# A change to a kernel

A Trainium2 kernel in Tile for eight cores. Each change is traced through the code before it is run; then its result is given, and at the end why.

## The inputs

From the reference program:

~~~python
kernel_name = 'mk_flamingo_gated_d1_seqx_r8_34ac9a'
~~~

The reference program's inputs, by name, type and shape, before any split over the cores:

~~~text
x: bfloat16 [16, 128, 256]
ctx_2048: bfloat16 [16, 128, 256]
g_xattn: bfloat16 [1]
g_ffn: bfloat16 [1]
L0_xattn_ssm_kernel: bfloat16 [16, 256]
L0_xattn_D: bfloat16 [16]
L0_ffn_w_norm: bfloat16 [256]
L0_ffn_w_router: bfloat16 [256, 32]
L0_ffn_w_gate: bfloat16 [32, 256, 176]
L0_ffn_w_up: bfloat16 [32, 256, 176]
L0_ffn_w_down: bfloat16 [32, 176, 256]
L0_ffn_sw_gate: bfloat16 [256, 704]
L0_ffn_sw_up: bfloat16 [256, 704]
L0_ffn_sw_down: bfloat16 [704, 256]
L0_ffn_w_shared_gate: bfloat16 [256, 1]
~~~

## The kernel

This version passes the check below.

~~~python
from concourse import mybir, bass
from concourse.masks import make_identity
BF = mybir.dt.bfloat16
F32 = mybir.dt.float32
F16 = mybir.dt.float16
U16 = mybir.dt.uint16
U8 = mybir.dt.uint8
I32 = mybir.dt.int32
ALU = mybir.AluOpType
ACT = mybir.ActivationFunctionType
ALL = ("core_a", "core_b", "hbm")
FT = [(0, 128), (128, 128), (256, 128), (384, 128), (512, 128), (640, 64)]
def bc(a, dim, n):
    shp = list(a.shape)
    shp[dim] = n
    return a.broadcast_to(shp)
def input_shard_spec():
    return {
        "x": (None, ALL, None),
        "ctx_2048": (None, ALL, None),
        "L0_xattn_ssm_kernel": (ALL, None),
        "L0_xattn_D": (ALL,),
        "L0_ffn_w_gate": (ALL, None, None),
        "L0_ffn_w_up": (ALL, None, None),
        "L0_ffn_w_down": (ALL, None, None),
    }
def kernel(tc, ins, outs):
    nc = tc.nc
    out = outs[0]
    G = [list(range(8))]
    pid = nc.partition_id()
    def kernel(sb, cp, psum_mm, psum_tr, psum_acc, every, mall, yall, fin):
        v, s, g, te, sy = nc.vector, nc.scalar, nc.gpsimd, nc.tensor, nc.sync
        def T(shape, dt=BF, name=None, pool=sb):
            return pool.tile(shape, dt, name=name)
        def mm(name="mm"):
            return psum_mm.tile([128, 512], F32, name=name, tag="mm")
        def tr(shape, dt, name="tr"):
            return psum_tr.tile(shape, dt, name=name, tag="tr")
        def acc(name="acc"):
            return psum_acc.tile([128, 512], F32, name=name, tag="acc")
        rows = lambda a, t: a[:, :, :].rearrange("b r l -> (b r) l")[t * 128:(t + 1) * 128, :]
        rows2 = lambda a: a[:, :, :].rearrange("b r l -> (b r) l").rearrange("(t p) l -> p t l", t=2)
        kp = nc.dram_tensor("kp", [2, 384], BF)
        ka = kp.ap()
        ctx_sb = T([128, 2, 256], name="ctx_sb")
        x_sb = T([128, 2, 256], name="x_sb")
        wz = T([128, 512], name="wz")
        Dsb = T([128, 2], name="Dsb")
        gg = T([128, 2], name="gg")
        Tk = T([128, 2, 256], name="Tk")
        wr = T([128, 2, 33], name="wr")
        wn = T([128, 2], name="wn")
        swg = T([128, 2, 704], name="swg")
        swu = T([128, 2, 704], name="swu")
        swd = T([128, 6, 256], name="swd")
        wg = T([128, 4, 2, 176], name="wg")
        wu = T([128, 4, 2, 176], name="wu")
        wd = T([88, 4, 2, 256], name="wd")
        dum = T([128, 2], F32, name="dum")
        sy.dma_start(out=ctx_sb[:], in_=rows2(ins["ctx_2048"]))
        s.dma_start(out=ka[:, 128:384], in_=ins["L0_xattn_ssm_kernel"][:, :])
        zer = T([2, 128], name="zer")
        v.memset(zer[:], 0.0)
        sy.dma_start(out=x_sb[:], in_=rows2(ins["x"]))
        sy.dma_start(out=ka[:, 0:128], in_=zer[:])
        sy.dma_start(out=Dsb[:], in_=bc(ins["L0_xattn_D"][:].unsqueeze(0), 0, 128))
        sy.dma_start(out=gg[:, 0:1], in_=bc(ins["g_xattn"][:].unsqueeze(0), 0, 128))
        sy.dma_start(out=gg[:, 1:2], in_=bc(ins["g_ffn"][:].unsqueeze(0), 0, 128))
        sy.dma_start(out=Tk[:], in_=bass.AP(tensor=ka.tensor, offset=ka.offset + 1, ap=[[1, 128], [384, 2], [1, 256]]))
        sy.dma_start(out=wr[:, :, 0:32], in_=ins["L0_ffn_w_router"][:, :].rearrange("(k p) e -> p k e", k=2))
        sy.dma_start(out=wr[:, :, 32:33], in_=ins["L0_ffn_w_shared_gate"][:, :].rearrange("(k p) e -> p k e", k=2))
        sy.dma_start(out=wn[:], in_=ins["L0_ffn_w_norm"][:].rearrange("(k p) -> p k", k=2))
        sy.dma_start(out=swg[:], in_=ins["L0_ffn_sw_gate"][:, :].rearrange("(k p) f -> p k f", k=2))
        sy.dma_start(out=swu[:], in_=ins["L0_ffn_sw_up"][:, :].rearrange("(k p) f -> p k f", k=2))
        sd = ins["L0_ffn_sw_down"]
        sy.dma_start(out=swd[:, 0:5, :], in_=sd[0:640, :].rearrange("(k p) d -> p k d", k=5))
        sy.dma_start(out=swd[0:64, 5, :], in_=sd[640:704, :])
        sy.dma_start(out=wg[:], in_=ins["L0_ffn_w_gate"][:, :, :].rearrange("e (k p) f -> p e k f", k=2))
        sy.dma_start(out=wu[:], in_=ins["L0_ffn_w_up"][:, :, :].rearrange("e (k p) f -> p e k f", k=2))
        sy.dma_start(out=wd[:], in_=ins["L0_ffn_w_down"][:, :, :].rearrange("e (k p) d -> p e k d", k=2))
        v.memset(dum[:], 0.0)
        v.memset(wz[:], 0.0)
        s.activation(dum[:], dum[:], ACT.Tanh)
        ident = T([128, 128], name="ident")
        make_identity(nc, ident[:])
        id32 = T([128, 128], F32, name="id32")
        id16 = T([128, 128], F16, name="id16")
        mhalf = T([128, 2], F32, name="mhalf")
        ones = T([128, 128], name="ones")
        TR = T([128, 128], name="TR")
        Z = T([128, 240], name="Z")
        anti = T([128, 128], name="anti")
        av32 = T([128, 128], F32, name="av32")
        sel = lambda o, i, pat, base, cm: g.affine_select(out=o, in_=i, pattern=pat, compare_op=ALU.is_ge, fill=0.0, base=base, channel_multiplier=cm)
        v.memset(ones[:], 1.0)
        v.memset(av32[:], 1.0 / 256)
        v.memset(anti[:], 0.0)
        v.memset(mhalf[:], -0.5)
        v.tensor_copy(id32[:], ident[:])
        v.tensor_copy(id16[:], ident[:])
        g.affine_select(out=anti[:], in_=anti[:], compare_op=ALU.not_equal, fill=1.0, base=-127, pattern=[[1, 128]], channel_multiplier=1)
        iota16 = T([128, 128, 14], name="iota16")
        g.iota(iota16[:], pattern=[[1, 128], [0, 14]], base=1, channel_multiplier=0, allow_small_or_imprecise_dtypes=True)
        iop = T([128, 1], F32, name="iop")
        g.iota(iop[:], pattern=[[0, 1]], base=1, channel_multiplier=1, allow_small_or_imprecise_dtypes=True)
        rst = T([128, 4, 16], name="rst")
        v.memset(rst[:], 1.0)
        v.memset(rst[:, :, 0:1], 0.0)
        v.memset(Z[:, 0:112], 0.0)
        v.memset(Z[:, 128:240], 1.0)
        def warm(n):
            w = mm("wps")
            for i in range(n):
                te.matmul(w[:], wz[:, 0:128], wz[:], start=True, stop=True)
        warm(4)
        tg = T([128, 2], F32, name="tg")
        crev = T([128, 2, 256], name="crev")
        ca = T([128, 2, 256], name="ca")
        cb = T([128, 2, 256], name="cb")
        kab = [[T([128, 2, 16, 16], name=f"k{w}_{t}") for t in range(2)] for w in range(3)]
        kT2, ka2, kb2 = kab
        for t in range(2):
            c0 = ctx_sb[:, t, 127:128]
            rv = bass.AP(tensor=c0.tensor, offset=c0.offset, ap=[list(c0.ap[0]), [128, 2], [-1, 128]])
            v.tensor_copy(crev[:, t].rearrange("p (a c) -> p a c", a=2), rv)
        v.tensor_scalar(ca[:].bitcast(U16), crev[:].bitcast(U16), 0xFFE0, None, ALU.bitwise_and)
        v.tensor_tensor(cb[:], crev[:], ca[:], ALU.subtract)
        for n, (t, w) in enumerate(((0, 0), (0, 1), (0, 2), (1, 0), (1, 2), (1, 1))):
            pool_, tag_ = ((psum_tr, "tr"), (psum_tr, "tr"), (psum_acc, "acc"), (psum_acc, "acc"), (psum_mm, "mm"), (psum_mm, "mm"))[n]
            pk = pool_.tile([128, 256], BF, name="kT", tag=tag_)
            for lb in range(2):
                te.transpose(pk[:, lb * 128:(lb + 1) * 128], (crev, ca, cb)[w][:, t, lb * 128:(lb + 1) * 128], ident[:])
            src = bc(pk[:].rearrange("p (b j) -> p b j", j=8).unsqueeze(2), 2, 2)
            s.activation(kab[w][t][:].rearrange("p l b (u j) -> p (l b) u j", u=2), src, ACT.Copy, scale=0.25)
            if n == 2:
                s.activation(tg[:], gg[:], ACT.Tanh)
        warm(9)
        st = T([128, 2, 6], F32, name="st")
        mv = T([128, 2, 2], F32, name="mv")
        rt = T([128, 2], F32, name="rt")
        AD = T([128, 2, 128], F16, name="AD")
        for t in range(2):
            v.bn_stats(st[:, t, :], x_sb[:, t, :])
        for t in range(2):
            v.bn_aggr(mv[:, t, :], st[:, t, :])
        v.tensor_scalar(rt[:], mv[:, :, 1], 1e-5, None, ALU.add)
        g.tensor_scalar(AD[:, 0, :], anti[:], Dsb[:, 0:1], None, ALU.mult)
        g.tensor_tensor(rt[:], rt[:], mhalf[:], ALU.pow)
        g.tensor_scalar(AD[:, 1, :], anti[:], Dsb[:, 1:2], None, ALU.mult)
        kv = [[[T([128, 16, 8, 8], F16, name=f"kv{t}{lb}{w}") for w in range(2)] for lb in range(2)] for t in range(2)]
        def mkkv(eng, t, lb, w):
            in0 = bc(kT2[t][:, lb, :, 0:8].unsqueeze(2), 2, 8)
            b0 = (ka2, kb2)[w][t][:, lb, :, 0:8]
            in1 = bass.AP(tensor=b0.tensor, offset=b0.offset, ap=[list(b0.ap[0]), [16, 16], [1, 8], [1, 8]])
            eng.tensor_tensor(kv[t][lb][w][:], in0, in1, ALU.mult)
        TA = T([128, 2, 128], F16, name="TA")
        q = [T([128, 256], F32, name=f"q{t}") for t in range(2)]
        qT2 = [T([128, 2, 16, 16], F32, name=f"qT2_{t}") for t in range(2)]
        pq = [None, None]
        def mkqn(t):
            s.activation(q[t][:], x_sb[:, t, :], ACT.Identity, scale=rt[:, t:t + 1], bias=qb[:, t:t + 1])
        def mkq(t):
            pq[t] = tr([128, 256], F32, "qT")
            for lb in range(2):
                te.transpose(pq[t][:, lb * 128:(lb + 1) * 128], q[t][:, lb * 128:(lb + 1) * 128], id32[:])
            src = bc(pq[t][:].rearrange("p (b j) -> p b j", j=8).unsqueeze(2), 2, 2)
            s.copy(qT2[t][:].rearrange("p l b (u j) -> p (l b) u j", u=2), src)
        qb = T([128, 2], F32, name="qb")
        wnf = T([128, 2], F32, name="wnf")
        mkkv(v, 0, 0, 0)
        mkkv(v, 0, 0, 1)
        v.tensor_scalar(rt[:], rt[:], tg[:, 0:1], 16.0, ALU.mult, ALU.mult)
        v.scalar_tensor_tensor(qb[:], mv[:, :, 0], -1.0, rt[:], ALU.mult, ALU.mult)
        v.tensor_tensor(TA[:], Tk[:, :, 0:128], AD[:], ALU.add)
        mkqn(0)
        mkkv(g, 1, 0, 1)
        mkkv(g, 1, 1, 1)
        mkkv(v, 0, 1, 0)
        mkkv(v, 0, 1, 1)
        mkkv(v, 1, 0, 0)
        v.tensor_scalar(wnf[:], wn[:], (1 + 1e-6) ** -0.5, None, ALU.mult)
        x1T = [acc(f"x1T{t}") for t in range(2)]
        prod = [[T([128, 8, 128], F32, name=f"prod{t}{lo}") for lo in range(2)] for t in range(2)]
        pad = [[T([128, 4, 128], F32, name=f"pad{t}{lo}") for lo in range(2)] for t in range(2)]
        Cs = {}
        def cmm(t, lo, h):
            Cs[t, lo, h] = C = mm("C")
            kvh = lambda lb, w: kv[t][lb][w][:].rearrange("p (b h) d j -> p b h (d j)", h=2)[:, :, h, :]
            Cv = C[:].rearrange("p (b c) -> p b c", b=8)
            terms = [(TA[:, h, :], lo, w) for w in range(2)]
            if lo == 1:
                terms = [(Tk[:, h, 128:256], 0, w) for w in range(2)] + terms
            for i, (st_, lb, w) in enumerate(terms):
                te.matmul(Cv, st_, kvh(lb, w), start=(i == 0), stop=(i == len(terms) - 1))
        def cprod(t, lo, h):
            C = Cs[t, lo, h]
            b0 = qT2[t][:, lo, h, 0:8]
            qv = bass.AP(tensor=b0.tensor, offset=b0.offset, ap=[list(b0.ap[0]), [32, 8], [1, 8], [1, 8]])
            pv = prod[t][lo][:].rearrange("p d (b h j) -> p b h d j", b=8, h=2)[:, :, h]
            v.tensor_tensor(pv, C[:].rearrange("p (b d j) -> p b d j", b=8, d=8), qv, ALU.mult)
        def conv(t, lo, h):
            cmm(t, lo, h)
            cprod(t, lo, h)
        def fold(eng, t, lo, h):
            hv = lambda a: a.rearrange("p d (b h j) -> p d b h j", b=8, h=2)[:, :, :, h]
            eng.tensor_tensor(hv(pad[t][lo][:]), hv(prod[t][lo][:, 0:4]), hv(prod[t][lo][:, 4:8]), ALU.add)
        def fold2(eng, t, lo):
            eng.tensor_tensor(pad[t][lo][:, 0:2], pad[t][lo][:, 0:2], pad[t][lo][:, 2:4], ALU.add)
        def dsum(t, lo):
            if lo == 0:
                for k in range(2):
                    te.matmul(x1T[t][:, k * 128:(k + 1) * 128], x_sb[:, t, k * 128:(k + 1) * 128], ident[:], start=(k == 0), stop=False)
            nd = 4 if (t, lo) == (0, 1) else 2
            for d in range(nd):
                te.matmul(x1T[t][:, lo * 128:(lo + 1) * 128], id32[:], pad[t][lo][:, d, :], start=False, stop=(d == nd - 1 and lo == 1))
        wr32 = T([128, 2, 33], F32, name="wr32")
        wrc = T([128, 2, 33], F32, name="wrc")
        cmm(0, 0, 0)
        mkq(0)
        mkqn(1)
        cmm(0, 0, 1)
        cprod(0, 0, 0)
        fold(g, 0, 0, 0)
        cprod(0, 0, 1)
        fold(g, 0, 0, 1)
        fold2(g, 0, 0)
        mkq(1)
        for k in range(2):
            s.activation(wr32[:, k, :], wr[:, k, :], ACT.Copy, scale=wnf[:, k:k + 1])
        mkkv(v, 1, 1, 0)
        conv(0, 1, 0)
        fold(g, 0, 1, 0)
        conv(0, 1, 1)
        fold(g, 0, 1, 1)
        conv(1, 0, 0)
        fold(g, 1, 0, 0)
        conv(1, 0, 1)
        fold(g, 1, 0, 1)
        fold2(g, 1, 0)
        conv(1, 1, 0)
        conv(1, 1, 1)
        fold(v, 1, 1, 0)
        fold(v, 1, 1, 1)
        fold2(v, 1, 1)
        dsum(0, 0)
        dsum(0, 1)
        wm = tr([128, 512], F32, "wm")
        for k in range(2):
            te.matmul(wm[:, 0:33], av32[:], wr32[:, k, :], start=(k == 0), stop=(k == 1))
        v.tensor_tensor(wrc[:], wr32[:], bc(wm[:, 0:33].unsqueeze(1), 1, 2), ALU.subtract)
        sel(TR[:], ones[:], [[1, 128]], 0, -1)
        v.tensor_copy(Z[:, 112:128], TR[:, bass.ds(pid * 16, 16)])
        x1s = [T([128, 256], F32, name=f"x1s{t}") for t in range(2)]
        xT = [T([128, 256], F32, name=f"xT{t}") for t in range(2)]
        lg = [None, None]
        st2 = T([128, 2, 6], F32, name="st2")
        mv2 = T([128, 2, 2], F32, name="mv2")
        rr = [T([128, 1], F32, name=f"rr{t}") for t in range(2)]
        xh = [T([128, 256], F16, name=f"xh{t}") for t in range(2)]
        m8 = [T([128, 8], F32, name=f"m8_{t}") for t in range(2)]
        nm = [T([128, 1], F32, name=f"nm{t}") for t in range(2)]
        mask = [T([128, 32], name=f"mask{t}") for t in range(2)]
        rp = T([128, 2, 32], F32, name="rp")
        lgs = [T([128, 1], F32, name=f"lgs{t}") for t in range(2)]
        x1 = [None, None]
        def xback(t):
            x1[t] = mm("x1")
            for k in range(2):
                te.transpose(x1[t][:, k * 128:(k + 1) * 128], xT[t][:, k * 128:(k + 1) * 128], id32[:])
        def logits(t):
            lg[t] = tr([128, 512], F32, "lg")
            for k in range(2):
                te.matmul(lg[t][:, 0:33], xT[t][:, k * 128:(k + 1) * 128], wrc[:, k, :], start=(k == 0), stop=(k == 1))
        def stats(t):
            v.bn_stats(st2[:, t, :], x1[t][:, 0:256])
            v.bn_aggr(mv2[:, t, :], st2[:, t, :])
            v.tensor_scalar(rr[t][:], mv2[:, t, 1:2], 1e-11 / (1 + 1e-6), None, ALU.add)
            g.tensor_tensor(rr[t][:], rr[t][:], mhalf[:, 0:1], ALU.pow)
            g.tensor_scalar(nm[t][:], m8[t][:, 0:1], rr[t][:, 0:1], -1.0, ALU.mult, ALU.mult)
        def bcast(dst, src, sem):
            inc = cp.remote_dma_broadcast_einops(dst[:], src[:], remote_sem=cp.sems[sem], repeat="R (b r) l -> S (R r) b l", sizes={"b": 8, "r": 16})
            cp.wait_inc(cp.sems[sem], inc, acquire=[dst[:]])
        def topk(t):
            l32 = lg[t][:, 0:32]
            v.max(m8[t][:], l32)
            v.memset(m8[t][:, 4:8], 3.0e38)
            v.match_replace(rp[:, t, :], m8[t][:], l32, 3.2e38)
            v.tensor_scalar(mask[t][:], rp[:, t, :], 3.1e38, None, ALU.is_ge)
        def norm(t):
            v.tensor_scalar(xh[t][:], x1[t][:, 0:256], mv2[:, t, 0:1], rr[t][:, 0:1], ALU.subtract, ALU.mult)
        ex = T([128, 2, 32], F32, name="ex")
        es = T([128, 2], F32, name="es")
        gs = T([128, 2], F32, name="gs")
        px = [None, None]
        xnT = [T([128, 2, 128], F16, name=f"xnT{t}") for t in range(2)]
        def expo(t):
            s.activation(ex[:, t, :], lg[t][:, 0:32], ACT.Exp, scale=rr[t][:, 0:1], bias=nm[t][:, 0:1], accum_out=es[:, t:t + 1])
            s.copy(lgs[t][:], lg[t][:, 32:33])
        def xntr(t):
            px[t] = psum_acc.tile([128, 2, 128], F16, name="xnTp", tag="acc")
            for k in range(2):
                te.transpose(px[t][:, k, :], xh[t][:, k * 128:(k + 1) * 128], id16[:])
        hs = [[T([128, 2, 128], name=f"hs{t}{fp}") for fp in range(3)] for t in range(2)]
        gu = {}
        def up(t, fp):
            gu[t, fp] = G_ = mm("gu")
            for i in range(2):
                f0, fs = FT[fp * 2 + i]
                for w, wt_ in enumerate((swg, swu)):
                    o = (w * 2 + i) * 128
                    for k in range(2):
                        te.matmul(G_[0:fs, o:o + 128], wt_[:, k, f0:f0 + fs], xnT[t][:, k, :], start=(k == 0), stop=(k == 1))
        def act(t, fp):
            G_ = gu[t, fp]
            sg = sb.tile([128, 256], BF, name="sg", tag="sg", bufs=3)
            hv = hs[t][fp][:].rearrange("p i c -> p (i c)")
            for r0, r1, c1 in ([(0, 128, 256)] if fp < 2 else [(0, 64, 256), (64, 128, 128)]):
                s.activation(sg[r0:r1, 0:c1], G_[r0:r1, 0:c1], ACT.Silu)
            for r0, r1, c1 in ([(0, 128, 256)] if fp < 2 else [(0, 64, 256), (64, 128, 128)]):
                v.tensor_tensor(hv[r0:r1, 0:c1], G_[r0:r1, 256:256 + c1], sg[r0:r1, 0:c1], ALU.mult)
        s.copy(xT[0][:], x1T[0][:, 0:256])
        dsum(1, 0)
        dsum(1, 1)
        s.copy(xT[1][:], x1T[1][:, 0:256])
        logits(0)
        xback(0)
        logits(1)
        xback(1)
        topk(0)
        bcast(mall[0], mask[0], 0)
        topk(1)
        bcast(mall[1], mask[1], 1)
        stats(0)
        stats(1)
        warm(2)
        for t in range(2):
            s.copy(x1s[t][:], x1[t][:, 0:256])
        norm(0)
        bcast(every[0], xh[0], 2)
        xntr(0)
        for k in range(2):
            s.activation(xnT[0][:, k, :], px[0][:, k, :], ACT.Copy, scale=wnf[:, k:k + 1])
        norm(1)
        bcast(every[1], xh[1], 3)
        expo(0)
        expo(1)
        warm(2)
        up(0, 0)
        xntr(1)
        for k in range(2):
            s.activation(xnT[1][:, k, :], px[1][:, k, :], ACT.Copy, scale=wnf[:, k:k + 1])
        s.activation(dum[:], dum[:], ACT.Silu)
        M2 = T([128, 4, 16], name="M2")
        I2 = T([128, 4, 16], name="I2")
        for t in range(2):
            v.tensor_copy(M2[:, :, t * 8:(t + 1) * 8], mall[t][:, :, bass.ds(pid * 4, 4)].rearrange("p b e -> p e b"))
        fl = lambda a: a[:].rearrange("p a b -> p (a b)")
        v.tensor_tensor_scan(fl(I2), fl(rst), fl(M2), 0.0, ALU.mult, ALU.add)
        pw = T([128, 2, 4, 8, 2], name="pw")
        pp = tr([128, 512], F32, "pp")
        pos = pp[:, 0:64].rearrange("p (e b) -> p e b", b=16)
        te.matmul(pos, TR[:], M2[:], start=True, stop=False)
        te.matmul(pos[:, :, 1:16], ones[:], I2[:, :, 0:15], start=False, stop=True)
        posx = T([128, 16, 4], name="posx")
        v.scalar_tensor_tensor(posx[:].rearrange("p b e -> p e b"), pos, 200.0, M2[:], ALU.min, ALU.mult)
        po = tr([128, 512], F32, "po")
        for t in range(2):
            for b in range(8):
                te.matmul(po[:, t * 32:t * 32 + 32], Z[:, 112 - 16 * b:240 - 16 * b], mall[t][:, b, :], start=(t == 0 and b == 0), stop=False)
        for b in range(8):
            te.matmul(po[:, 32:64], ones[:], mall[0][:, b, :], start=False, stop=(b == 7))
        Pt = {}
        xe_ps = [None, None]
        xeT = [[T([128, 2, 128], F16, name=f"xeT{ep}{k}") for k in range(2)] for ep in range(2)]
        def mkP(ep, b0, b1):
            Pt[ep, b0] = P = T([128, 128, b1 - b0, 2], name=f"P{ep}_{b0}")
            in0 = bc(posx[:, b0:b1, ep * 2:ep * 2 + 2].unsqueeze(1), 1, 128)
            v.tensor_tensor(P[:], in0, iota16[:].rearrange("p s (a e) -> p s a e", e=2)[:, :, 0:b1 - b0, :], ALU.is_equal)
            for b in range(b0, b1):
                Pt[ep, b] = P[:, :, b - b0, :]
        def gather(ep, b0, b1):
            if b0 == 0:
                xe_ps[ep] = mm(f"xe{ep}")
            for b in range(b0, b1):
                for k in range(2):
                    te.matmul(xe_ps[ep][:, k * 256:(k + 1) * 256].rearrange("p (s e) -> p s e", e=2), every[b // 8][:, b % 8, k * 128:(k + 1) * 128], Pt[ep, b], start=(b == 0 and k == 0), stop=(b == 12 and k == 1))
        def rest():
            with tc.If(need < 128):
                for ep in range(2):
                    mkP(ep, 13, 16)
                for ep in range(2):
                    gather(ep, 13, 16)
        def xevac(ep):
            s.activation(xeT[ep][0][:], xe_ps[ep][:, 0:256].rearrange("p (s e) -> p e s", e=2), ACT.Copy, scale=wnf[:, 0:1])
            v.tensor_scalar(xeT[ep][1][:], xe_ps[ep][:, 256:512].rearrange("p (s e) -> p e s", e=2), wnf[:, 1:2], None, ALU.mult)
        re_ = lambda a: a.rearrange("p (R e) -> p R e", e=4)
        v.reciprocal(es[:], es[:])
        for t in range(2):
            v.tensor_scalar(pw[:, 1, :, :, t].rearrange("p e R -> p R e"), ex[:, t, :].rearrange("p (R e) -> p R e", e=4), es[:, t:t + 1], tg[:, 1:2], ALU.mult, ALU.mult)
        for t in range(2):
            v.scalar_tensor_tensor(pw[:, 0, :, :, t].rearrange("p e R -> p R e"), re_(po[:, t * 32:t * 32 + 32]), 200.0, re_(mask[t][:]), ALU.min, ALU.mult)
        mkP(0, 0, 4)
        cnt = T([128, 1], I32, name="cnt")
        v.tensor_reduce(cnt[96:128, :], pos[96:128, :, 12], axis=mybir.AxisListType.X, op=ALU.min)
        up(0, 1)
        pT_ps = tr([128, 128], BF, "pT")
        te.transpose(pT_ps[:], pw[:].rearrange("p i e R t -> p (i e R t)"), ident[:])
        pT8 = T([64, 128], U8, name="pT8")
        wT = T([128, 128], name="wT")
        s.copy(pT8[:], pT_ps[0:64, :])
        s.copy(wT[64:128, :], pT_ps[64:128, :])
        pd = nc.dram_tensor("pd", [64, 128], U8)
        wdr = nc.dram_tensor("wdr", [64, 128], BF)
        pda, wda = pd.ap(), wdr.ap()
        sy.dma_start(out=pda[:, :], in_=pT8[:])
        s.dma_start(out=wda[:, :], in_=wT[64:128, :])
        pB, wB = [None] * 4, [None] * 4
        def rowload(dst, a, e):
            w = dst is wB
            dst[e] = sb.tile([128, 8, 2, 128], BF if w else U8, name="wB" if w else "pB", tag="wB" if w else "pB", bufs=3)
            sy.dma_start(out=dst[e][:].rearrange("p R t k -> p (R t k)"), in_=bass.AP(tensor=a.tensor, offset=a.offset + e * 2048, ap=[[0, 128], [1, 2048]]))
        for dst, a, e in ((pB, pda, 0), (pB, pda, 3), (wB, wda, 0), (wB, wda, 3), (pB, pda, 1), (wB, wda, 1)):
            rowload(dst, a, e)
        mkP(0, 4, 9)
        mkP(0, 9, 13)
        act(0, 0)
        mkP(1, 0, 1)
        up(0, 2)
        gather(0, 0, 12)
        gather(1, 0, 1)
        need = nc.values_load(cnt[127:128, 0:1], engines=[mybir.EngineType.PE, mybir.EngineType.DVE])
        rest()
        act(0, 1)
        mkP(1, 1, 7)
        act(0, 2)
        gather(0, 12, 13)
        xevac(0)
        mkP(1, 7, 13)
        up(1, 0)
        up(1, 1)
        r1 = T([128, 2], F32, name="r1")
        b1 = T([128, 2], F32, name="b1")
        b2 = T([128, 2], F32, name="b2")
        gl = T([128, 2], F32, name="gl")
        base = [T([128, 256], F32, name=f"base{t}") for t in range(2)]
        g.tensor_scalar(r1[:], mv2[:, :, 1], 1e-5, None, ALU.add)
        g.tensor_tensor(r1[:], r1[:], mhalf[:], ALU.pow)
        g.tensor_scalar(b1[:], r1[:], tg[:, 1:2], None, ALU.mult)
        g.tensor_tensor(b2[:], b1[:], mv2[:, :, 0], ALU.mult)
        g.tensor_scalar(b2[:], b2[:], -1.0, None, ALU.mult)
        g.tensor_scalar(b1[:], b1[:], 1.0, None, ALU.add)
        for t in range(2):
            g.tensor_scalar(gl[:, t:t + 1], lgs[t][:], rr[t][:, 0:1], None, ALU.mult)
        s.activation(gs[:], gl[:], ACT.Tanh, scale=0.5)
        g.tensor_scalar(gs[:], gs[:], 0.5, 0.5, ALU.mult, ALU.add)
        g.tensor_scalar(gs[:], gs[:], tg[:, 1:2], None, ALU.mult)
        y = [T([128, 256], name=f"y{e}") for e in range(4)]
        incy = [None] * 4
        gue = [None] * 4
        he = [None] * 4
        shp = [acc(f"shp{t}") for t in range(2)]
        def sdown(t):
            for fi, (f0, fs) in enumerate(FT):
                te.matmul(shp[t][:, 0:256], hs[t][fi // 2][0:fs, fi % 2, :], swd[0:fs, fi, :], start=(fi == 0), stop=(fi == 5))
        def addbase(t):
            v.scalar_tensor_tensor(base[t][:], shp[t][:, 0:256], gs[:, t:t + 1], base[t][:], ALU.mult, ALU.add)
        def eup(e):
            gue[e] = mm("gue")
            for w, wt_ in enumerate((wg, wu)):
                for ft in range(2):
                    for k in range(2):
                        o = (w * 2 + ft) * 128
                        te.matmul(gue[e][0:88, o:o + 128], wt_[:, e, k, ft * 88:(ft + 1) * 88], xeT[e // 2][k][:, e % 2, :], start=(k == 0), stop=(k == 1))
        def eact(e):
            sge = sb.tile([88, 256], BF, name="sge", tag="sge", bufs=2)
            he[e] = sb.tile([88, 256], BF, name="he", tag="he", bufs=2)
            s.activation(sge[:], gue[e][0:88, 0:256], ACT.Silu)
            v.tensor_tensor(he[e][:], gue[e][0:88, 256:512], sge[:], ALU.mult)
        def edown(e):
            yp = mm("yp")
            for ft in range(2):
                te.matmul(yp[:, 0:256], he[e][:, ft * 128:(ft + 1) * 128], wd[:, e, ft, :], start=(ft == 0), stop=(ft == 1))
            s.copy(y[e][:], yp[:, 0:256])
            incy[e] = cp.remote_dma_broadcast_einops(yall[e][:], y[e][:], remote_sem=cp.sems[4 + e], repeat="R p f -> S p R f")
            cp.wait_inc(cp.sems[4 + e], incy[e], acquire=[yall[e][:]])
        PT = [T([128, 8, 2, 128], name=f"PT{e}") for e in range(4)]
        def mkPT(e, part=0):
            if e < 3:
                v.scalar_tensor_tensor(PT[e][:], pB[e][:], iop[:, 0:1], wB[e][:], ALU.is_equal, ALU.mult)
            elif part == 0:
                g.tensor_scalar(PT[e][:], pB[e][:], iop[:, 0:1], None, ALU.is_equal)
            else:
                g.tensor_tensor(PT[e][:], PT[e][:], wB[e][:], ALU.mult)
        def combine(e, t):
            for R in range(8):
                te.matmul(op[t][:, 0:256], PT[e][:, R, t, :], yall[e][:, R, :], start=(e == 0 and R == 0), stop=(e == 3 and R == 7))
        def finish(t):
            res = T([128, 256], name=f"res{t}")
            v.tensor_tensor(res[:], op[t][:, 0:256], base[t][:], ALU.add)
            incf = cp.remote_dma_broadcast_einops(fin[t][:], res[:], remote_sem=cp.sems[8 + t], repeat="R (b r) l -> S (R r) b l", sizes={"b": 8, "r": 16})
            cp.wait_inc(cp.sems[8 + t], incf, acquire=[fin[t][:]])
            sy.dma_start(out=out[t * 8:(t + 1) * 8, :, :].rearrange("b p l -> p b l"), in_=fin[t][:])
        eup(0)
        eact(0)
        act(1, 0)
        act(1, 1)
        gather(1, 1, 7)
        mkPT(0)
        rowload(pB, pda, 2)
        rowload(wB, wda, 2)
        eup(1)
        eact(1)
        gather(1, 7, 13)
        mkPT(3, 0)
        edown(0)
        edown(1)
        mkPT(3, 1)
        xevac(1)
        up(1, 2)
        mkPT(1)
        eup(2)
        eact(2)
        eup(3)
        eact(3)
        act(1, 2)
        mkPT(2)
        sdown(0)
        op = [tr([128, 512], F32, f"op{t}") for t in range(2)]
        combine(0, 0)
        edown(2)
        edown(3)
        for t in range(2):
            s.activation(base[t][:], x1s[t][:], ACT.Identity, scale=b1[:, t:t + 1], bias=b2[:, t:t + 1])
        addbase(0)
        combine(0, 1)
        combine(1, 0)
        combine(1, 1)
        sdown(1)
        addbase(1)
        combine(2, 0)
        combine(3, 0)
        finish(0)
        combine(2, 1)
        combine(3, 1)
        finish(1)
    with tc.sbuf_pool(name="sb", bufs=1) as sb, tc.psum_pool(name="pmm", bufs=4) as psum_mm, tc.psum_pool(name="ptr", bufs=2) as psum_tr, tc.psum_pool(name="pacc", bufs=2) as psum_acc:
        every = [sb.tile([128, 8, 256], F16, name=f"every{t}") for t in range(2)]
        mall = [sb.tile([128, 8, 32], BF, name=f"mall{t}") for t in range(2)]
        yall = [sb.tile([128, 8, 256], BF, name=f"yall{e}") for e in range(4)]
        fin = [sb.tile([128, 8, 256], BF, name=f"fin{t}") for t in range(2)]
        with tc.collective(replica_groups=G, shared_outs=[a[:] for a in every + mall + yall + fin], sems=10) as cp:
            with tc.manual_schedule():
                kernel(sb, cp, psum_mm, psum_tr, psum_acc, every, mall, yall, fin)
~~~

## The check

Each version is built for the chip and then run in the instruction-level simulator with its race detector on. The run must end, and the outputs must be finite and agree with the reference within bounds. A version can fail by a data race, a semaphore race, a deadlock, NaN or inf, wrong values, a read of memory that it has not written, or a refusal by the build. The simulator fills memory that was never written with NaN and refuses most reads of bytes that still belong to an earlier tile. Tile gives a tile its slot at its first write; tiles of one tag take their slots in the order in which the code first writes them, while other ready work may be reordered; a deadlock over slots is found when the kernel is built. The race detector takes semaphore waits and drains, with what follows from them, as order. Queue order serves between TensorE's matmuls and transposes, except in the row-tile case below; on another engine it does not order a compute instruction's write after an earlier compute instruction's read, whatever the distance. It also counts as data races, when nothing orders them, two engines on one PSUM bank and 32-partition quadrant, reads included; two matmuls from different row tiles of one tiling mode into one bank and quadrant; and two Pool instructions in which different Q7 cores both read or both write the same 16 partitions, the cores being counted from each operand's start partition. A wait on an engine's compute instruction covers its earlier compute instructions. Most reads of SBUF or PSUM bytes last written under another tensor's name are refused, padding included.

## Change 1, to the kernel above

~~~diff
--- before.py
+++ after.py
@@ -135,7 +135,7 @@
             s.activation(kab[w][t][:].rearrange("p l b (u j) -> p (l b) u j", u=2), src, ACT.Copy, scale=0.25)
             if n == 2:
                 s.activation(tg[:], gg[:], ACT.Tanh)
-        warm(9)
+        warm(7)
         st = T([128, 2, 6], F32, name="st")
         mv = T([128, 2, 2], F32, name="mv")
         rt = T([128, 2], F32, name="rt")
@@ -208,12 +208,12 @@
         def fold2(eng, t, lo):
             eng.tensor_tensor(pad[t][lo][:, 0:2], pad[t][lo][:, 0:2], pad[t][lo][:, 2:4], ALU.add)
         def dsum(t, lo):
-            if lo == 0:
+            if (t, lo) in ((0, 0), (1, 1)):
                 for k in range(2):
                     te.matmul(x1T[t][:, k * 128:(k + 1) * 128], x_sb[:, t, k * 128:(k + 1) * 128], ident[:], start=(k == 0), stop=False)
             nd = 4 if (t, lo) == (0, 1) else 2
             for d in range(nd):
-                te.matmul(x1T[t][:, lo * 128:(lo + 1) * 128], id32[:], pad[t][lo][:, d, :], start=False, stop=(d == nd - 1 and lo == 1))
+                te.matmul(x1T[t][:, lo * 128:(lo + 1) * 128], id32[:], pad[t][lo][:, d, :], start=False, stop=(d == nd - 1 and lo != t))
         wr32 = T([128, 2, 33], F32, name="wr32")
         wrc = T([128, 2, 33], F32, name="wrc")
         cmm(0, 0, 0)
@@ -225,13 +225,15 @@
         cprod(0, 0, 1)
         fold(g, 0, 0, 1)
         fold2(g, 0, 0)
-        mkq(1)
         for k in range(2):
             s.activation(wr32[:, k, :], wr[:, k, :], ACT.Copy, scale=wnf[:, k:k + 1])
         mkkv(v, 1, 1, 0)
-        conv(0, 1, 0)
+        cmm(0, 1, 0)
+        cmm(0, 1, 1)
+        mkq(1)
+        cprod(0, 1, 0)
         fold(g, 0, 1, 0)
-        conv(0, 1, 1)
+        cprod(0, 1, 1)
         fold(g, 0, 1, 1)
         conv(1, 0, 0)
         fold(g, 1, 0, 0)
@@ -277,7 +279,6 @@
             v.bn_aggr(mv2[:, t, :], st2[:, t, :])
             v.tensor_scalar(rr[t][:], mv2[:, t, 1:2], 1e-11 / (1 + 1e-6), None, ALU.add)
             g.tensor_tensor(rr[t][:], rr[t][:], mhalf[:, 0:1], ALU.pow)
-            g.tensor_scalar(nm[t][:], m8[t][:, 0:1], rr[t][:, 0:1], -1.0, ALU.mult, ALU.mult)
         def bcast(dst, src, sem):
             inc = cp.remote_dma_broadcast_einops(dst[:], src[:], remote_sem=cp.sems[sem], repeat="R (b r) l -> S (R r) b l", sizes={"b": 8, "r": 16})
             cp.wait_inc(cp.sems[sem], inc, acquire=[dst[:]])
@@ -320,8 +321,8 @@
             for r0, r1, c1 in ([(0, 128, 256)] if fp < 2 else [(0, 64, 256), (64, 128, 128)]):
                 v.tensor_tensor(hv[r0:r1, 0:c1], G_[r0:r1, 256:256 + c1], sg[r0:r1, 0:c1], ALU.mult)
         s.copy(xT[0][:], x1T[0][:, 0:256])
+        dsum(1, 1)
         dsum(1, 0)
-        dsum(1, 1)
         s.copy(xT[1][:], x1T[1][:, 0:256])
         logits(0)
         xback(0)
@@ -333,43 +334,42 @@
         bcast(mall[1], mask[1], 1)
         stats(0)
         stats(1)
-        warm(2)
-        for t in range(2):
+        for t in range(2):
+            g.tensor_scalar(nm[t][:], m8[t][:, 0:1], rr[t][:, 0:1], -1.0, ALU.mult, ALU.mult)
             s.copy(x1s[t][:], x1[t][:, 0:256])
+        warm(5)
         norm(0)
         bcast(every[0], xh[0], 2)
-        xntr(0)
-        for k in range(2):
-            s.activation(xnT[0][:, k, :], px[0][:, k, :], ACT.Copy, scale=wnf[:, k:k + 1])
-        norm(1)
-        bcast(every[1], xh[1], 3)
-        expo(0)
-        expo(1)
-        warm(2)
-        up(0, 0)
-        xntr(1)
-        for k in range(2):
-            s.activation(xnT[1][:, k, :], px[1][:, k, :], ACT.Copy, scale=wnf[:, k:k + 1])
-        s.activation(dum[:], dum[:], ACT.Silu)
         M2 = T([128, 4, 16], name="M2")
         I2 = T([128, 4, 16], name="I2")
         for t in range(2):
             v.tensor_copy(M2[:, :, t * 8:(t + 1) * 8], mall[t][:, :, bass.ds(pid * 4, 4)].rearrange("p b e -> p e b"))
         fl = lambda a: a[:].rearrange("p a b -> p (a b)")
         v.tensor_tensor_scan(fl(I2), fl(rst), fl(M2), 0.0, ALU.mult, ALU.add)
+        norm(1)
+        bcast(every[1], xh[1], 3)
         pw = T([128, 2, 4, 8, 2], name="pw")
+        po = tr([128, 512], F32, "po")
+        for t in range(2):
+            for b in range(8):
+                te.matmul(po[:, t * 32:t * 32 + 32], Z[:, 112 - 16 * b:240 - 16 * b], mall[t][:, b, :], start=(t == 0 and b == 0), stop=False)
+        for b in range(8):
+            te.matmul(po[:, 32:64], ones[:], mall[0][:, b, :], start=False, stop=(b == 7))
         pp = tr([128, 512], F32, "pp")
         pos = pp[:, 0:64].rearrange("p (e b) -> p e b", b=16)
         te.matmul(pos, TR[:], M2[:], start=True, stop=False)
         te.matmul(pos[:, :, 1:16], ones[:], I2[:, :, 0:15], start=False, stop=True)
         posx = T([128, 16, 4], name="posx")
         v.scalar_tensor_tensor(posx[:].rearrange("p b e -> p e b"), pos, 200.0, M2[:], ALU.min, ALU.mult)
-        po = tr([128, 512], F32, "po")
-        for t in range(2):
-            for b in range(8):
-                te.matmul(po[:, t * 32:t * 32 + 32], Z[:, 112 - 16 * b:240 - 16 * b], mall[t][:, b, :], start=(t == 0 and b == 0), stop=False)
-        for b in range(8):
-            te.matmul(po[:, 32:64], ones[:], mall[0][:, b, :], start=False, stop=(b == 7))
+        xntr(0)
+        for k in range(2):
+            s.activation(xnT[0][:, k, :], px[0][:, k, :], ACT.Copy, scale=wnf[:, k:k + 1])
+        expo(0)
+        expo(1)
+        up(0, 0)
+        xntr(1)
+        for k in range(2):
+            s.activation(xnT[1][:, k, :], px[1][:, k, :], ACT.Copy, scale=wnf[:, k:k + 1])
         Pt = {}
         xe_ps = [None, None]
         xeT = [[T([128, 2, 128], F16, name=f"xeT{ep}{k}") for k in range(2)] for ep in range(2)]
@@ -415,6 +415,7 @@
         pda, wda = pd.ap(), wdr.ap()
         sy.dma_start(out=pda[:, :], in_=pT8[:])
         s.dma_start(out=wda[:, :], in_=wT[64:128, :])
+        s.activation(dum[:], dum[:], ACT.Silu)
         pB, wB = [None] * 4, [None] * 4
         def rowload(dst, a, e):
             w = dst is wB
~~~

### Trace

1. The diff, hunk by hunk.
- `warm(9)` becomes `warm(7)`: fewer dummy matmuls into one `mm` bank.
- `dsum`: for t=1 the opening matmuls move from lo=0 to lo=1, and the `stop` condition becomes `lo != t`. Bank: `x1T[1]`, tag `acc`.
- `mkq(1)` moves behind `cmm(0,1,0)` and `cmm(0,1,1)`; the two `conv` calls are split. Tags `mm`, `tr`.
- `nm` leaves `stats` and is computed in the later loop over t, on Pool.
- The calls `dsum(1,0)`, `dsum(1,1)` are swapped.
- The large hunk: `warm(2)` becomes `warm(5)` after the `x1s` copies and the other `warm(2)` goes; `M2`, the scan, `norm(1)`, then `po`, `pp`, `posx` come before `xntr(0)`, the `xnT` copies, `expo(0)`, `expo(1)`, `up(0,0)`, `xntr(1)`. `po` now precedes `pp`. Tags `tr`, `acc`, `mm`.
- The `dum` Silu activation moves behind the `wda` DMA.

2. Warm counts. `warm(n)` takes one `mm("wps")` tile and writes it n times, each with `start=True, stop=True`. Nothing reads it. 7, 5 or 0 matmuls change only timing, and the removed call removes one `mm` tile. Closed.

3. Does `x1T[1]` still sum correctly? Issue is now `dsum(1,1)` then `dsum(1,0)`. In `dsum(1,1)`: k=0 writes columns 0:128 with start, clearing the bits of the whole bank; k=1 writes 128:256 without start and overwrites, since its bits are clear. Then d=0,1 add `pad[1][1][:, d]` onto columns 128:256, with `stop=(d == 1 and 1 != 1)` false. `dsum(1,0)` opens nothing, adds `pad[1][0]` d=0,1 onto 0:128, and stops at d=1 because `0 != 1`. The Trainium skill's PSUM page has the first `first_mm` clear the bits of the bank, with later unflagged writes overwriting or adding, so both halves are complete. For t=0 the order is lo=0, lo=1: opens at (0,0), nd is 2 then 4, stop at lo=1. `fold2(v,1,1)` and `fold2(g,1,0)` both precede, so nd=2 fits. Closed by `if (t, lo) in ((0, 0), (1, 1))`.

4. Do the split convs run out of `mm` slots? There are 4. C(0,0,0) and C(0,0,1) are read by their `cprod`s earlier in the code. C(0,1,0) and C(0,1,1) are then written together, with at most these two unread. C(1,0,0) follows after both `cprod(0,1,*)`. `qT2[0]`, read by `cprod(0,1,*)`, comes from `mkq(0)`. `qT2[1]`, first read by `cprod(1,0,0)`, comes from `mkq(1)`, still earlier. `q[1]` comes from `mkqn(1)`, earlier again. The second `qT` is still the second of those tiles under `tr`. Closed.

5. `nm`. `g.tensor_scalar(nm[t][:], m8[t][:, 0:1], rr[t][:, 0:1], -1.0, ...)` now runs after both `stats`. `m8[t]` is written by `topk(t)`, whose memset touches 4:8 only; `rr[t]` by the Pool `pow`. The first reader of `nm` is `expo`, still later. All operands are SBUF, as Pool requires. Closed.

6. The broadcasts. `M2` on DVE reads `mall`, acquired by `cp.wait_inc` on sems 0 and 1, and now precedes `norm(1)`. Can two cores wait on each other? Masks are sent from `topk(0)` and `topk(1)`, which stand before any `mall` read on each core. No core needs a peer's `xh[1]` to send a mask. Sem numbers and increments are unchanged. `I2` is written by the scan before the `pos` matmul. Closed.

7. `dum` Silu. The operand is the zeroed [128,2] tile, still on ScalarE, and no other step reads the result. Closed.

8. The `tr` tag: 2 slots, each one bank. First writes in code order after the change: kT, kT, qT0, qT1, wm, lg0, lg1, `po`, `pp`, pT, op0, op1. Call the slots A and B in rotation: qT0 A, qT1 B, wm A, lg0 B, lg1 A. Before `lg0` is written, `mkq(1)`'s `s.copy` has read qT1; before `lg1`, the `wrc` subtract has read wm. So at the first `po` matmul both slots hold logits.

9. Are the logits read out by then? Readers of `lg[t]`: `topk(t)` (`v.max`, `v.match_replace`), earlier; and `expo(t)`: `s.activation(ex[:, t, :], lg[t][:, 0:32], ACT.Exp, ...)` and `s.copy(lgs[t][:], lg[t][:, 32:33])`. `expo(0)` and `expo(1)` now stand after `po`, `pp` and `posx`. A slot is released after all accessors of its tile, so `po` needs `expo(0)` to finish and `pp` needs `expo(1)`. In the earlier version both `expo` calls stood before `pp` and `po`, so the slots were free.

10. What does `expo(0)` need in turn? On ScalarE the code puts the two copies `s.activation(xnT[0][:, k, :], px[0][:, k, :], ...)` ahead of it. They read `px[0]`, written by `xntr(0)`: TensorE transposes that stand after the last `po` and `pp` matmul. In code order the chain is: `po` matmul (TensorE) → release of lg0 → `expo(0)` (ScalarE) → `xnT[0]` copies (ScalarE, earlier) → `xntr(0)` (TensorE, behind `po`) → `po` matmul. That is a cycle. Even without the copies, the release of lg0 lies after the allocation that waits for it in the emitted sequence.

11. Can reordering break the cycle? `xntr(0)` has no data dependency on `po`: it reads `xh[0]` and `id16` and takes an `acc` slot freed when `xT[0]` was copied from `x1T[0]`. If the scheduler may lift ready work past the blocked `po`, then `xntr(0)`, the copies and `expo(0)` go first, lg0 is freed, and `po` follows. Likewise `expo(1)` frees lg1 for `pp`. However the whole body runs under `with tc.manual_schedule():`, whose name and hand-placed `warm` calls point to code order being kept per engine. Its implementation is not printed. Every other tag turn in the printed kernel (`mm`, `acc`, `sg`, `sge`, `he`, `pB`, `wB`) has the old tile's last read ahead of the new tile's first write in the code, which suits a strict order; this is the only place where that breaks.

12. Could the new tile instead overwrite lg0, making `expo` read foreign bytes? The slot is granted only on release after all accessors, so the outcome is a wait and not a stale read.

13. Remaining places. With `po` before `pp`, the later `pT` takes po's slot: `po` is last read by the `pw` ops and `pp` by `cnt`, both before the transpose. `acc`: `px[0]`, `px[1]` after x1T0, x1T1, then `shp`, whose writes come after the `xnT` copies. `mm`: x1[0], x1[1], wps, gu00, with x1 read by `norm` before `up(0,0)`. No further fault.

14. Weighing. Arithmetic, semaphores and broadcasts hold. The one fault is the `tr` slot cycle of steps 9 and 10: two live logits tiles hold both slots while `po` is asked for ahead of their last readers. If code order is kept, it bites on every schedule and is found at build as a deadlock; only free reordering under `manual_schedule` would rescue it. The forecast is a deadlock over `tr`.

Verdict before the run: it deadlocks (chance of passing: 20 in 100).

### Result

The version deadlocked.

~~~text
concourse.bass_interp.DeadlockException: Deadlock detected!
Tile po_469 (needed by I-470, InstMatmult from kernel.py::355) is waiting for a slot of tag 'tr' of pool 'ptr' (bufs=2); all of that tag's slots are held by lg_415, lg_421.
If the tiles on a line above must be live at the same time, raise bufs= for their tag or give some of them another tag.
Core 0, ins I-471, InstMatmult from kernel.py::355 deadlocked waiting for instruction I-470, InstMatmult from kernel.py::355 to start in instruction I-471
Core 0, ins I-472, InstMatmult from kernel.py::355 deadlocked waiting for instruction I-471, InstMatmult from kernel.py::355 to start in instruction I-472
Core 0, ins I-479, InstMatmult from kernel.py::355 deadlocked waiting for instruction I-477, InstMatmult from kernels/tile_own_d
~~~

## Trying a fix

Steps 9 and 10 found this fault: po_469 is refused a slot because lg_415 and lg_421 hold both of ptr's bufs=2. Their last readers, expo(0) and expo(1), stand behind po. They need only lg, rr and nm, so they can move ahead of it.

~~~diff
--- before.py
+++ after.py
@@ -350,4 +350,6 @@
         bcast(every[1], xh[1], 3)
         pw = T([128, 2, 4, 8, 2], name="pw")
+        expo(0)
+        expo(1)
         po = tr([128, 512], F32, "po")
         for t in range(2):
@@ -365,6 +367,4 @@
         for k in range(2):
             s.activation(xnT[0][:, k, :], px[0][:, k, :], ACT.Copy, scale=wnf[:, k:k + 1])
-        expo(0)
-        expo(1)
         up(0, 0)
         xntr(1)
~~~

Both logits tiles are now fully read in code order before po and pp take the two tr slots, and expo no longer stands behind the xnT copies. Its inputs rr and nm are written earlier, and no tile is added. pT still follows the last reads of po and pp. The remaining risk is a second fault, hidden by the first, in the moved mask, acc or mm work; recounting those turns showed none. Chance of passing: 88 in 100.

The patched version passed the check.

The pass confirms that `po` and `pp` find their slots once both `expo` calls come first, and that no second fault stops the check; the patched version was not run on a chip. The patch cures the fault. It gives up the change's placing of `expo` behind `po`, `pp` and the `xnT[0]` copies. Moving `xntr(0)` and those copies ahead of `po` along with `expo` would also break the circle, untried.

## Why change 1 failed

The deciding rule is the check text's: a tile gets its slot at its first write. When all of the tag's slots are held, that write waits until an older tile of the tag is released, after all its accesses. Under `manual_schedule`, TensorE work queued behind a blocked first write cannot supply what those accesses need. Before the change, both `expo` calls stood ahead of `pp` and `po`, and the transposes in `xntr(0)` stood ahead of them too.

On a chip. The build stops while the instructions are being ordered, so no program exists and nothing reaches a chip.

The trace in hindsight. The forecast of a deadlock over `tr` was right, and steps 8 to 10 decided it.

Step 11 left open whether ready work would be lifted past the blocked `po`. The failing run settles that `xntr(0)` was not. Step 10's remark "Even without the copies" is true of the code order, but no run tests whether that order alone would deadlock: without the copies `expo(0)` would not depend on TensorE work behind `po`, and the patched version moves `expo` ahead of both. Step 12's view that the outcome is a wait, not stale bytes, is borne out.

To carry over. When a change under `manual_schedule` moves a tile's first write ahead of the last reads of older tiles of its tag, count that tag's live tiles there and follow the blocked engine's queue to see whether those reads depend on work behind it.
